# Rebalancing the first stage's engines: norm means moved to ScalarE, softplus log add moved to VectorE, routing count, B/C store, decays and first scatter rescheduled, an Exp table preload in each round

A Trainium2 kernel in raw Bass, reviewed for correctness before it was run.

## The reference

~~~python
import numpy as np
import jax
import jax.numpy as jnp
def _softmax(x, axis=-1):
    return jax.nn.softmax(x, axis=axis)
def _gelu(x):
    return jax.nn.gelu(x, approximate=True)
def _silu(x):
    return jax.nn.silu(x)
def _sigmoid(x):
    return jax.nn.sigmoid(x)
def _layernorm(x, axis=-1, eps=1e-05):
    m = jnp.mean(x, axis=axis, keepdims=True)
    v = jnp.var(x, axis=axis, keepdims=True)
    return (x - m) / jnp.sqrt(v + eps)
def _scatter_add(tgt, idx, src, axis=0):
    return tgt.at[idx].add(src)
def _segment_sum(src, seg, n):
    return jax.ops.segment_sum(src, seg, n)
kernel_name = 'mk_seq_postln_d1_jaxref_r4_309a5f'
def setup_inputs(seed: int=0):
    np.random.seed(seed)
    _w = jnp.asarray
    def _L0_attn_setup():
        import jax, jax.numpy as jnp
        import numpy as np
        D_MODEL, D_STATE, D_CONV = (256, 16, 4)
        B_, L_ = (4, 512)
        LN_EPS = 1e-05
        def _silu(v):
            return v * jax.nn.sigmoid(v)
        def _mamba_fwd(x, in_proj_w, in_proj_b, conv_w, conv_b, bc_w, bc_b, dt_w, dt_b, A_log, D, out_w, out_b, ln_g, ln_b):
            b, l, d = x.shape
            x_proj = x @ in_proj_w.T + in_proj_b
            x_ssm, x_gate = jnp.split(x_proj, 2, axis=-1)
            xc = lax.conv_general_dilated(x_ssm.transpose(0, 2, 1), conv_w, window_strides=(1,), padding=[(D_CONV - 1, 0)], feature_group_count=d, dimension_numbers=('NCH', 'OIH', 'NCH'))
            x_conv = _silu((xc + conv_b[None, :, None]).transpose(0, 2, 1))
            BC = x_conv @ bc_w.T + bc_b
            Bm, Cm = jnp.split(BC, 2, axis=-1)
            dt = jax.nn.softplus(x_conv @ dt_w.T + dt_b)
            A = -jnp.exp(A_log)
            def step(h, inp):
                xt, dtt, Bt, Ct = inp
                dA = jnp.exp(dtt[:, :, None] * A)
                dB = dtt[:, :, None] * Bt[:, None, :]
                h = h * dA + dB * xt[:, :, None]
                y = jnp.einsum('bdn,bn->bd', h, Ct) + xt * D
                return (h, y)
            h0 = jnp.zeros((b, d, D_STATE), x.dtype)
            xs = (x_conv.transpose(1, 0, 2), dt.transpose(1, 0, 2), Bm.transpose(1, 0, 2), Cm.transpose(1, 0, 2))
            _, ys = lax.scan(step, h0, xs)
            y = ys.transpose(1, 0, 2)
            y = y * _silu(x_gate)
            out = y @ out_w.T + out_b
            z = out + x
            mu = jnp.mean(z, axis=-1, keepdims=True)
            var = jnp.var(z, axis=-1, keepdims=True)
            return (z - mu) * jax.lax.rsqrt(var + LN_EPS) * ln_g + ln_b
        from jax import lax
        key = jax.random.key(seed)
        ks = jax.random.split(key, 16)
        s = 0.02
        return {'x': jax.random.normal(ks[0], (B_, L_, D_MODEL), jnp.float32), 'in_proj_w': jax.random.normal(ks[1], (2 * D_MODEL, D_MODEL), jnp.float32) * s, 'in_proj_b': jnp.zeros((2 * D_MODEL,), jnp.float32), 'conv_w': jax.random.normal(ks[2], (D_MODEL, 1, D_CONV), jnp.float32) * s, 'conv_b': jnp.zeros((D_MODEL,), jnp.float32), 'bc_w': jax.random.normal(ks[3], (2 * D_STATE, D_MODEL), jnp.float32) * s, 'bc_b': jnp.zeros((2 * D_STATE,), jnp.float32), 'dt_w': jax.random.normal(ks[4], (D_MODEL, D_MODEL), jnp.float32) * s, 'dt_b': jnp.zeros((D_MODEL,), jnp.float32), 'A_log': jax.random.normal(ks[5], (D_MODEL, D_STATE), jnp.float32), 'D': jnp.ones((D_MODEL,), jnp.float32), 'out_w': jax.random.normal(ks[6], (D_MODEL, D_MODEL), jnp.float32) * s, 'out_b': jnp.zeros((D_MODEL,), jnp.float32), 'ln_g': jnp.ones((D_MODEL,), jnp.float32), 'ln_b': jnp.zeros((D_MODEL,), jnp.float32)}
    _L0_attn_in = _L0_attn_setup()
    def _L0_ffn_setup():
        import jax, jax.numpy as jnp
        import numpy as np
        SWIGLU_ALPHA = 1.702
        SWIGLU_LIMIT = 7.0
        TOP_K = 4
        key = jax.random.key(seed)
        k = jax.random.split(key, 5)
        B, S, D, E, I = (2, 256, 256, 8, 512)
        return {'hidden_states': jax.random.normal(k[0], (B, S, D), dtype=jnp.float32), 'router_weight': jax.random.normal(k[1], (E, D), dtype=jnp.float32) * 0.02, 'router_bias': jnp.zeros((E,), dtype=jnp.float32), 'gate_up_proj': jax.random.normal(k[2], (E, 2 * I, D), dtype=jnp.float32) * 0.02, 'gate_up_proj_bias': jnp.zeros((E, 2 * I), dtype=jnp.float32), 'down_proj': jax.random.normal(k[3], (E, D, I), dtype=jnp.float32) * 0.02, 'down_proj_bias': jnp.zeros((E, D), dtype=jnp.float32)}
    _L0_ffn_in = _L0_ffn_setup()
    _d = {'L0_attn_x': _L0_attn_in['x'], 'L0_attn_in_proj_w': _L0_attn_in['in_proj_w'], 'L0_attn_in_proj_b': _L0_attn_in['in_proj_b'], 'L0_attn_conv_w': _L0_attn_in['conv_w'], 'L0_attn_conv_b': _L0_attn_in['conv_b'], 'L0_attn_bc_w': _L0_attn_in['bc_w'], 'L0_attn_bc_b': _L0_attn_in['bc_b'], 'L0_attn_dt_w': _L0_attn_in['dt_w'], 'L0_attn_dt_b': _L0_attn_in['dt_b'], 'L0_attn_A_log': _L0_attn_in['A_log'], 'L0_attn_D': _L0_attn_in['D'], 'L0_attn_out_w': _L0_attn_in['out_w'], 'L0_attn_out_b': _L0_attn_in['out_b'], 'L0_attn_ln_g': _L0_attn_in['ln_g'], 'L0_attn_ln_b': _L0_attn_in['ln_b'], 'L0_ffn_router_weight': _L0_ffn_in['router_weight'], 'L0_ffn_router_bias': _L0_ffn_in['router_bias'], 'L0_ffn_gate_up_proj': _L0_ffn_in['gate_up_proj'], 'L0_ffn_gate_up_proj_bias': _L0_ffn_in['gate_up_proj_bias'], 'L0_ffn_down_proj': _L0_ffn_in['down_proj'], 'L0_ffn_down_proj_bias': _L0_ffn_in['down_proj_bias']}
    _x0 = _d['L0_attn_x']
    _d['L0_attn_x'] = jax.random.normal(jax.random.fold_in(jax.random.key(seed), 1), (8, 512, 256), dtype=_x0.dtype)
    del _x0
    return _d
def reference(L0_attn_x, L0_attn_in_proj_w, L0_attn_in_proj_b, L0_attn_conv_w, L0_attn_conv_b, L0_attn_bc_w, L0_attn_bc_b, L0_attn_dt_w, L0_attn_dt_b, L0_attn_A_log, L0_attn_D, L0_attn_out_w, L0_attn_out_b, L0_attn_ln_g, L0_attn_ln_b, L0_ffn_router_weight, L0_ffn_router_bias, L0_ffn_gate_up_proj, L0_ffn_gate_up_proj_bias, L0_ffn_down_proj, L0_ffn_down_proj_bias):
    def _L0_attn_ref(x, in_proj_w, in_proj_b, conv_w, conv_b, bc_w, bc_b, dt_w, dt_b, A_log, D, out_w, out_b, ln_g, ln_b):
        import jax, jax.numpy as jnp
        import numpy as np
        D_MODEL, D_STATE, D_CONV = (256, 16, 4)
        B_, L_ = (4, 512)
        LN_EPS = 1e-05
        def _silu(v):
            return v * jax.nn.sigmoid(v)
        def _mamba_fwd(x, in_proj_w, in_proj_b, conv_w, conv_b, bc_w, bc_b, dt_w, dt_b, A_log, D, out_w, out_b, ln_g, ln_b):
            b, l, d = x.shape
            x_proj = x @ in_proj_w.T + in_proj_b
            x_ssm, x_gate = jnp.split(x_proj, 2, axis=-1)
            xc = lax.conv_general_dilated(x_ssm.transpose(0, 2, 1), conv_w, window_strides=(1,), padding=[(D_CONV - 1, 0)], feature_group_count=d, dimension_numbers=('NCH', 'OIH', 'NCH'))
            x_conv = _silu((xc + conv_b[None, :, None]).transpose(0, 2, 1))
            BC = x_conv @ bc_w.T + bc_b
            Bm, Cm = jnp.split(BC, 2, axis=-1)
            dt = jax.nn.softplus(x_conv @ dt_w.T + dt_b)
            A = -jnp.exp(A_log)
            def step(h, inp):
                xt, dtt, Bt, Ct = inp
                dA = jnp.exp(dtt[:, :, None] * A)
                dB = dtt[:, :, None] * Bt[:, None, :]
                h = h * dA + dB * xt[:, :, None]
                y = jnp.einsum('bdn,bn->bd', h, Ct) + xt * D
                return (h, y)
            h0 = jnp.zeros((b, d, D_STATE), x.dtype)
            xs = (x_conv.transpose(1, 0, 2), dt.transpose(1, 0, 2), Bm.transpose(1, 0, 2), Cm.transpose(1, 0, 2))
            _, ys = lax.scan(step, h0, xs)
            y = ys.transpose(1, 0, 2)
            y = y * _silu(x_gate)
            out = y @ out_w.T + out_b
            z = out + x
            mu = jnp.mean(z, axis=-1, keepdims=True)
            var = jnp.var(z, axis=-1, keepdims=True)
            return (z - mu) * jax.lax.rsqrt(var + LN_EPS) * ln_g + ln_b
        from jax import lax
        return _mamba_fwd(x, in_proj_w, in_proj_b, conv_w, conv_b, bc_w, bc_b, dt_w, dt_b, A_log, D, out_w, out_b, ln_g, ln_b)
    def _L0_ffn_ref(hidden_states, router_weight, router_bias, gate_up_proj, gate_up_proj_bias, down_proj, down_proj_bias):
        import jax, jax.numpy as jnp
        import numpy as np
        SWIGLU_ALPHA = 1.702
        SWIGLU_LIMIT = 7.0
        TOP_K = 4
        B, S, D = hidden_states.shape
        E = router_weight.shape[0]
        x = hidden_states.reshape(-1, D)
        N = x.shape[0]
        logits = x @ router_weight.T + router_bias
        topk_logits, topk_idx = jax.lax.top_k(logits, TOP_K)
        topk_w = jax.nn.softmax(topk_logits.astype(jnp.float32), axis=-1)
        combine = jnp.zeros((N, E), dtype=jnp.float32)
        combine = combine.at[jnp.arange(N)[:, None], topk_idx].set(topk_w)
        gate_up = jnp.einsum('nd,ejd->nej', x, gate_up_proj) + gate_up_proj_bias
        gate, up = jnp.split(gate_up, 2, axis=-1)
        gate = jnp.minimum(gate, SWIGLU_LIMIT)
        up = jnp.clip(up, -SWIGLU_LIMIT, SWIGLU_LIMIT)
        act = (up + 1.0) * gate * jax.nn.sigmoid(SWIGLU_ALPHA * gate)
        out = jnp.einsum('nei,edi->ned', act, down_proj) + down_proj_bias
        y = jnp.einsum('ned,ne->nd', out, combine.astype(out.dtype))
        return y.reshape(B, S, D)
    x = L0_attn_x
    x = _layernorm(x + _L0_attn_ref(x, L0_attn_in_proj_w, L0_attn_in_proj_b, L0_attn_conv_w, L0_attn_conv_b, L0_attn_bc_w, L0_attn_bc_b, L0_attn_dt_w, L0_attn_dt_b, L0_attn_A_log, L0_attn_D, L0_attn_out_w, L0_attn_out_b, L0_attn_ln_g, L0_attn_ln_b), axis=-1)
    x = _layernorm(x + _L0_ffn_ref(x, L0_ffn_router_weight, L0_ffn_router_bias, L0_ffn_gate_up_proj, L0_ffn_gate_up_proj_bias, L0_ffn_down_proj, L0_ffn_down_proj_bias), axis=-1)
    return x
_drawn_inputs = setup_inputs
def setup_inputs(seed=0):
    import zlib
    import numpy as np
    out = dict(_drawn_inputs(seed))
    spreads = {'L0_attn_in_proj_b': (0.0, 0.8),
     'L0_attn_conv_b': (0.0, 0.8),
     'L0_attn_bc_b': (0.0, 0.8),
     'L0_attn_dt_b': (0.0, 0.8),
     'L0_attn_D': (1.0, 0.6),
     'L0_attn_out_b': (0.0, 0.1),
     'L0_attn_ln_g': (1.0, 0.2),
     'L0_attn_ln_b': (0.0, 0.1),
     'L0_ffn_router_bias': (0.0, 0.323),
     'L0_ffn_gate_up_proj_bias': (0.0, 0.574),
     'L0_ffn_down_proj_bias': (0.0, 0.1)}
    factors = {'L0_attn_in_proj_w': 8.0,
     'L0_attn_conv_w': 8.0,
     'L0_attn_bc_w': 8.0,
     'L0_attn_dt_w': 8.0,
     'L0_attn_A_log': 8.0,
     'L0_attn_out_w': 8.0}
    for name, (base, spread) in spreads.items():
        noise = np.random.default_rng([zlib.crc32(name.encode()), seed]).standard_normal(out[name].shape)
        drawn = base * np.exp(spread * noise) if base else spread * noise
        out[name] = jnp.asarray(drawn.astype(out[name].dtype))
    for name, factor in factors.items():
        out[name] = (out[name] * factor).astype(out[name].dtype)
    return out
~~~

## The kernel before

This version passed the check below.

Parts that the change does not touch are left out, as marked.

~~~python
from contextlib import ExitStack
import numpy as np
import concourse.bass as bass
from concourse import mybir
F32 = mybir.dt.float32
F32R = mybir.dt.float32r
BF16 = mybir.dt.bfloat16
U32 = mybir.dt.uint32
I32 = mybir.dt.int32
ALU = mybir.AluOpType
ACT = mybir.ActivationFunctionType
AX = mybir.AxisListType
P = 128
SEQS, LEN, D = 8, 512, 256
TOKENS = SEQS * LEN
STATE, TAPS = 16, 4
HALVES = D // P
CHPG = P // STATE
GROUPS = D // CHPG
SLOTS = STATE
TT = LEN // P
EPS = 1e-5
E, TOPK, INNER = 8, 4, 512
ALPHA, LIMIT = 1.702, 7.0
TOP = ALPHA * LIMIT / (1.0 + float(np.exp(-ALPHA * LIMIT)))
TILE = 512
SUBS = TILE // P
ROW = 272
COL_TOKEN, COL_WEIGHT = D, D + 1
QUEUE = TOKENS + TILE
CH = INNER // P
KD = D // P
W_GU, W_D, W_B = KD * 2 * INNER, CH * D, 2 * CH + D
W_ALL = W_GU + W_D + W_B
# ... lines 35 to 42 left out
class Round:
    FIRST, LAST = -1, SEQS + 1
# ... lines 45 to 53 left out
    def blocks(self):
        d, a, c = self.d, self.a, self.c
        scanning, over = d and self.b, d and not self.b
        return (["tr0", "tr1", "rt"] * d + ["in0", "in1"] * a + ["cnt"] * scanning + ["o0", "o1"] * c + ["cnt"] * over
                + ["cv0", "cv1", "dt0", "dt1", "bc", "in2", "in3"] * a)
    def block(self, name):
        start = sum(len(Round(Seq(0, i), i).blocks()) for i in range(Round.FIRST, self.like))
        k = start + self.blocks().index(name)
        return k % 2, k // 2 + 1
ROUNDS = [Round(Seq(0, i), i) for i in range(Round.FIRST, Round.LAST + 1)]
# ... lines 64 to 81 left out
EARLY, EARLY_SEQS = 4, 5
assert EARLY_SEQS * LEN * TOPK - E * (TILE - 1) > (EARLY - 1) * TILE
TILES = TOKENS * TOPK // TILE + E
PLANNED = TILES + 2
CONSTANTS = constants()
# ... lines 87 to 105 left out
NW = 2 * D + D + D + 2 * STATE
FIRST_SMALL = (("ident", P), ("rate", GROUPS), ("b_bc", 2), ("b_or_c", 2), ("b_in", 4), ("b_conv", HALVES),
               ("b_dt", HALVES), ("skip", HALVES), ("taps", HALVES, TAPS))
SMALL = FIRST_SMALL + (("wr", KD, E), ("lower", E, E), ("upper", E, E), ("slot", TOPK, E), ("queue", E),
# ... lines 110 to 113 left out
def build(nc, ctx, ins, out):
    def sem(name):
        return ctx.enter_context(nc.semaphore(name))
    def sb(name, *shape, dt=F32, at=ctx):
        return at.enter_context(nc.sbuf_tensor(name, [P, *shape], dt))
# ... lines 119 to 123 left out
    def ps(name, cols, at=ctx):
        return at.enter_context(nc.psum_tensor(name, [P, cols], F32))
    queues = nc.dram_tensor("queues", [E * QUEUE + TILE, ROW], F32).ap()
    total = nc.dram_tensor("total", [TOKENS + TILE, D], F32).ap()
    bc_rows = nc.dram_tensor("bc_rows", [2, STATE, 2, LEN], F32).ap()
    GU = KD * 2 * INNER
    NWE = GU + CH * D
# ... lines 131 to 140 left out
    FIRST_COLS = sum(int(np.prod(shape)) for _, *shape in FIRST_SMALL)
# ... lines 142 to 153 left out
    expo = sb("expo", HALVES, LEN)
    rest = sb("rest", HALVES, LEN)
    lg = sb("lg", TT, E)
    rank = sb("rank", TT, E)
# ... lines 158 to 163 left out
    spot_sum = sb("spot_sum", TT, TOPK)
    index = [sb(f"index{i}", TT * TOPK, dt=U32) for i in range(2)]
    used_i = sb("used_i", E, dt=I32)
    one = ctx.enter_context(ExitStack())
    IN, DT_, OUT, BC = 0, 2 * D, 3 * D, 4 * D
# ... lines 169 to 176 left out
    A = KD * LEN
# ... lines 178 to 182 left out
    RING, AHEAD = 4, 6
    SKEW = 14
# ... lines 185 to 200 left out
    z = sb("z", TT, D, at=one)
    row_sum = sb("row_sum", 2, TT, at=one)
    var = sb("var", 2, TT, at=one)
    squares = sb("squares", TT, D, dt=BF16, at=one)
    neg_mean = sb("neg_mean", 2, TT, at=one)
    neg_16th = sb("neg_16th", 2, TT, at=one)
    norm_c = sb("norm_c", 3, TT, at=one)
    rstd = sb("rstd", 2, TT, at=one)
    x1t = sb("x1t", KD, LEN, at=one)
    logp = x1t
    cmp = sb("cmp", TT, E, E, at=one)
    last_stats = sb("last_stats", TT, 6, at=one)
# ... lines 213 to 222 left out
    bank_full = [sem(f"bank_full{i}") for i in range(2)]
    bank_read = [sem(f"bank_read{i}") for i in range(2)]
    s_silu, s_exp, s_log, s_sg, s_rest, s_sum, s_dt, s_u = (
        sem(n) for n in ("s_silu", "s_exp", "s_log", "s_sg", "s_rest", "s_sum", "s_dt", "s_u"))
    s_put = [sem(f"s_put{i}") for i in range(2)]
    s_rep = [sem(f"s_rep{i}") for i in range(RING)]
    s_order, s_decay, s_bu, s_state, s_read, s_added = (
        sem(n) for n in ("s_order", "s_decay", "s_bu", "s_state", "s_read", "s_added"))
    s_y = sem("s_y")
    s_mean, s_var, s_eps, s_pow, s_rstd = (sem(n) for n in ("s_mean", "s_var", "s_eps", "s_pow", "s_rstd"))
    s_normed1, s_scaled, s_x1 = (sem(n) for n in ("s_normed1", "s_scaled", "s_x1"))
    s_offset, s_t, s_less = sem("s_offset"), sem("s_t"), sem("s_less")
# ... lines 235 to 241 left out
    s_total = [sem(f"s_total{i}") for i in range(2)]
    s_residual = sem("s_residual")
    ROUTE_STEPS = 12
    SMALLEST = 2.0 ** -126
    WARM = 12
# ... lines 247 to 251 left out
    FIRST_SETUP, SETUP = 16 * len(first_loads), 16 * len(loads)
    def after(eng, s, n):
        if not isinstance(n, int) or n > 0:
            eng.wait_ge(s, n)
    PAIRS = SLOTS // 2
# ... lines 257 to 267 left out
    def full(eng, r, name):
        bank, n = r.block(name)
        eng.wait_ge(bank_full[bank], n)
        return p_bank[bank], bank_read[bank]
    c_tile, past = part(flat(expo[:, :, :]), 0, PLANNED, E), part(flat(expo[:, :, :]), PLANNED * E, 2, PLANNED, E)
    t_expert, t_start, t_row, t_valid = (rest[:, 0, PLANNED * i:PLANNED * (i + 1)] for i in range(4))
    one_row, used, full_e, early_upto, early_first, tiles_e, done, upto, first, start_e = (
        rest[:, 1, E * i:E * (i + 1)] for i in range(10))
    pairs_f = rest[:, 1, 10 * E:10 * E + 1]
    pone.close()
    one.close()
# ... lines 279 to 306 left out
    ADDS = 16 * SUBS
    LAG = 2
# ... lines 309 to 368 left out
    def copy_weights(act, t, part):
# ... lines 370 to 372 left out
        if part == 2:
            after(act, s_down, CH * (t.n - 1))
        at = slice(part * GU // 2, (part + 1) * GU // 2) if part < 2 else slice(GU, NWE)
        act.activation(wh[t.p][:, at], raw_w[t.p][:, at], ACT.Copy).then_inc(s_wh, 1)
    def rest_of_weights(dve, t, part):
        dve.wait_ge(s_wh, 3 * t.n + 1 + part)
        if part == 0:
            after(dve, s_gu, CH * (t.n - 1))
        if part == 2:
            after(dve, s_down, CH * (t.n - 1))
        at = slice(part * GU // 2, (part + 1) * GU // 2) if part < 2 else slice(GU, NWE)
        last = dve.tensor_tensor(wl[t.p][:, at], raw_w[t.p][:, at], wh[t.p][:, at].bitcast(F32), ALU.subtract)
        if part > 0:
# ... lines 386 to 393 left out
    AHEAD_OF_LOOP = CH
# ... lines 395 to 407 left out
    def read_gate(act, t, i):
# ... lines 409 to 412 left out
        after(act, s_a, n - 1)
        act.activation(gate_v[i % 2][:, :], p_g[i % 2][:, :], ACT.Silu, bias=bias[t.p][:, 0, i:i + 1], scale=ALPHA)
    def read_up(act, t, i):
        act.activation(up_v[i % 2][:, :], p_up[i % 2][:, :], ACT.Identity, bias=bias[t.p][:, 1, i:i + 1])\
# ... lines 417 to 426 left out
    def copy_product(act, t, i):
        n = CH * t.n + i
        act.wait_ge(s_a, n + 1)
        after(act, s_down, n - CH + 1)
        act.activation(ah[:, i, :], a_v[i % 2][:, :], ACT.Copy).then_inc(s_ah, 1)
    def copy_tile(act, t, k):
        act.wait_ge(s_tr, KD * t.n + k + 1)
        if k == 0:
            after(act, s_gu, CH * (t.n - 1))
        act.activation(xh[t.p][:, k, :], p_x[k][:, :], ACT.Copy).then_inc(s_xh, 1)
    def rest_of_tile(dve, t, k):
        dve.wait_ge(s_xh, KD * t.n + k + 1)
# ... lines 439 to 469 left out
    def pe_stage1(pe):
# ... lines 471 to 488 left out
        def block(r, name):
            bank, n = r.block(name)
            after(pe, bank_read[bank], n - 1)
            return p_bank[bank], bank_full[bank]
        def product(out, weight, rhs, stop=True):
# ... lines 494 to 503 left out
        def convolve(r, h, some):
            if r.like == Round.FIRST:
                pe.wait_ge(s_set_dve, 2)
            if 0 in some:
                bank, _ = block(r, f"cv{h}")
                src, n = r.block(f"in{h}")
                pe.wait_ge(bank_read[src], n)
            b, _ = r.block(f"cv{h}")
            for j in some:
# ... lines 513 to 552 left out
        def route(r):
            bank, done = block(r, "rt")
            for k in range(KD):
                src, n = r.block(f"tr{k}")
                pe.wait_ge(bank_read[src], n)
            for t in range(TT):
                for k in range(KD):
# ... lines 560 to 573 left out
        for r in ROUNDS:
            for t in range(SLOTS):
# ... lines 576 to 580 left out
                if t < 2 and r.c:
                    sum_states(r.s.at(-1), SLOTS - 2 + t)
                if r.d and t == 0 and r.like != SEQS:
                    transpose_rows(r, 0)
                    transpose_rows(r, 1)
                if r.last and t == 0:
                    up_projection(pe, Seq(0, 0), CH - 1)
                if r.d and t == 1:
                    route(r)
                if r.a and t == 2:
                    project(r, 0)
                    project(r, 1)
                if r.d and r.b and t == 3:
                    count(r)
                if r.c and t == 3:
                    project_out(r, 0)
                    project_out(r, 1)
                if r.like == SEQS and t == 4:
                    for i in range(AHEAD_OF_LOOP - 1):
                        if i == 2:
                            count(r)
                        up_projection(pe, Seq(0, 0), i)
                if r.last and t == 4:
                    count(r)
                if r.a and t == 4:
# ... lines 606 to 623 left out
    def act_stage1(act):
        first, second = Seq(0, 0), Seq(0, 1)
        def load_table(func):
            act.activation(table[:, :], table[:, :], func).then_inc(s_table, 1)
        act.wait_ge(s_set_dve, 1)
        load_table(ACT.Silu)
        act.wait_ge(s_first, FIRST_SETUP)
        def rate_rows():
            act.wait_ge(s_order, 1)
            for h in range(HALVES):
                last = act.activation(rate_t[0:STATE, h, :], p_y[h][0:STATE, 0:P], ACT.Copy)
            last.then_inc(s_set_act, 1)
        def rate_exp():
            act.wait_ge(s_order, 2)
            act.activation(flat(rate[:, :, :]), p_u[:, 0:GROUPS], ACT.Exp).then_inc(s_set_act, 1)
        def store_in(r, m):
            s = r.s.at(1)
            bank, done = full(act, r, f"in{m}")
            if m == 2:
                after(act, s_y, s.n - 1)
            to = xpad[:, m, TAPS - 1:TAPS - 1 + LEN] if m < 2 else sg[s.p][:, m - 2, :]
            act.activation(to, bank[:, :], ACT.Identity, bias=b_in[:, m:m + 1]).then_inc(done, 1)
        def store_conv(r, h):
            s = r.s.at(1)
            bank, done = full(act, r, f"cv{h}")
            after(act, s_added, SLOTS * (s.n - 2) + 1)
            func = ACT.Silu if r.like == Round.FIRST else ACT.Identity
            act.activation(xc[s.p][:, h, :], bank[:, :], func, bias=b_conv[:, h:h + 1]).then_inc(done, 1)
        def silu(r):
            s = r.s.at(1)
            for name in ("cv0", "cv1"):
                bank, n = r.block(name)
                act.wait_ge(bank_read[bank], n)
            if r.like == Round.FIRST:
                act.activation(table[:, :], table[:, :], ACT.Copy).then_inc(s_silu, 1)
            else:
                act.activation(flat(xc[s.p][:, :, :]), flat(xc[s.p][:, :, :]), ACT.Silu).then_inc(s_silu, 1)
        def silu_gate(r):
            s = r.s.at(1)
            for name in ("in2", "in3"):
                bank, n = r.block(name)
                act.wait_ge(bank_read[bank], n)
            act.activation(flat(sg[s.p][:, :, :]), flat(sg[s.p][:, :, :]), ACT.Silu).then_inc(s_sg, 1)
        def store_dt(r, h):
            bank, done = full(act, r, f"dt{h}")
            if h == 0 and r.b:
                act.wait_ge(s_dt, r.s.n + 1)
            act.activation(relu[:, h, :], bank[:, :], ACT.Relu, bias=b_dt[:, h:h + 1])
            act.activation(expo[:, h, :], bank[:, :], ACT.Abs, bias=b_dt[:, h:h + 1]).then_inc(done, 1)
        def softplus_exp(r):
            s = r.s.at(1)
            bank, n = r.block("dt1")
            act.wait_ge(bank_read[bank], n)
            act.activation(flat(expo[:, :, :]), flat(expo[:, :, :]), ACT.Exp, scale=-1.0).then_inc(s_exp, 1)
            act.wait_ge(s_exp, s.n + 1)
            act.activation(flat(rest[:, :, :]), flat(expo[:, :, :]), ACT.Identity, bias=1.0).then_inc(s_t, 1)
            if r.like > Round.FIRST:
                act.wait_ge(s_t, s.n + 1)
                act.activation(flat(rest[:, :, :]), flat(rest[:, :, :]), ACT.Identity, bias=1.0, scale=-1.0).then_inc(s_less, 1)
        def softplus_log(r):
            if r.d:
                full(act, r, "rt")
            act.activation(flat(logp[:, :, :]), flat(expo[:, :, :]), ACT.Ln, bias=1.0).then_inc(s_log, 1)
        def store_bc(r):
            s = r.s.at(1)
            bank, done = full(act, r, "bc")
            if r.b:
# ... lines 691 to 695 left out
        def decays(s, t):
# ... lines 697 to 699 left out
            for h in range(HALVES):
                act.activation(decay[(SLOTS * s.n + t) % AHEAD][:, h, 1:LEN], dt[s.p][:, h, 1:LEN], ACT.Exp, scale=rate[:, h, t:t + 1])\
                   .then_inc(s_decay, 1)
        def load_x(r):
            s = r.s
            after(act, s_residual, s.n)
            act.dma_start(x[:, :, :], ins["x"][bass.ds(s.n, 1), :, :].rearrange("s (t p) d -> (s p) t d", p=P))\
               .then_inc(s_x, 16)
        def start_total(r):
            s = r.s.at(-1)
            act.wait_ge(s_x1, s.n + 1)
            act.dma_start(total_rows[bass.ds(s.n, 1), :, :, :].rearrange("s p t d -> (s p) t d"),
                          rows[s.p][:, :, 0:D]).then_inc(s_total[s.p], 16)
        def take_out(r, b):
            bank, done = full(act, r, f"o{b}")
            for i in range(2):
                t = 2 * b + i
                last = act.activation(z[:, t, :], bank[:, i * D:(i + 1) * D], ACT.Copy, accum_out=row_sum[:, 0, t:t + 1])
            last.then_inc(done, 1)
        def variance(s, which):
            act.wait_ge(s_mean, 2 * s.n + which + 1)
            for t in range(TT):
                last = act.activation(squares[:, t, :], z[:, t, :], ACT.Square, bias=neg_16th[:, which, t:t + 1],
                                      scale=1.0 / 16, accum_out=var[:, which, t:t + 1])
            last.then_inc(s_var, 1)
        def apply_norm(s, which, to, done):
            act.wait_ge(s_rstd, 2 * s.n + which + 1)
            for t in range(TT):
                last = act.activation(to[:, t, 0:D], z[:, t, :], ACT.Identity, bias=neg_mean[:, which, t:t + 1],
                                      scale=rstd[:, which, t:t + 1])
            last.then_inc(done, 1)
        def second_norm(r):
            s = r.s.at(-1)
            after(act, s_left, s.n)
            apply_norm(s, 1, rows[s.p], s_x1)
        def store_x1t(r, k):
            bank, done = full(act, r, f"tr{k}")
            act.wait_ge(s_sum, SEQS if not r.a else r.s.n + 1)
            act.activation(x1t[:, k, :], bank[:, :], ACT.Copy).then_inc(done, 1)
        def router_exp(r):
            s = r.s.at(-2)
            act.wait_ge(s_rexp, 2 * s.n + 1)
            act.activation(flat(ex[:, :, :]), flat(ex[:, :, :]), ACT.Exp).then_inc(s_rexp, 1)
        DECAYS = {0: (2,), 1: (3,), 2: (4, 5), 3: (6,), 4: (7, 8), 5: (9,), 6: (10,), 7: (11,), 8: (12,), 10: (13,),
                  12: (14,), 13: (15,)}
        for r in ROUNDS:
            for t in range(SLOTS):
                if r.like == SEQS and t == 3:
                    act.wait_ge(s_y, SEQS)
                    for k in range(KD):
                        copy_tile(act, first, k)
                if r.last and t == 3:
                    copy_product(act, first, 0)
                    copy_product(act, first, 1)
                    for i in (2, 3):
                        read_gate(act, first, i)
                        read_up(act, first, i)
                    for k in range(KD):
                        copy_tile(act, second, k)
                    copy_product(act, first, 2)
                if r.d and t == 3:
                    router_exp(r)
                if r.a and t == 7:
                    store_conv(r, 1)
                    silu(r)
                    if r.like == Round.FIRST:
                        act.wait_ge(s_silu, 1)
                        load_table(ACT.Exp)
                if r.a and t == 9:
                    softplus_exp(r)
                    if r.like == Round.FIRST:
                        softplus_log(r)
                        rate_exp()
                if r.a and t in (11, 12):
                    store_in(r, t - 9)
                if r.b and t == 7:
                    silu_gate(ROUNDS[ROUNDS.index(r) - 1])
                if r.like == Round.FIRST and t == SLOTS - 1:
                    act.wait_ge(s_set_dve, SET_DVE)
                    for i in range(2):
                        decays(r.s.at(1), i)
                if r.b:
                    for i in DECAYS.get(t, ()):
                        decays(r.s, i)
                if r.next_b and r.b and t >= SLOTS - 2:
                    decays(r.s.at(1), t - SLOTS + 2)
                if r.a and r.b and t == 10:
                    softplus_log(r)
                if r.like == SEQS and t == 0:
# ... lines 789 to 793 left out
                if r.d and t == 0:
                    store_x1t(r, 0)
                    store_x1t(r, 1)
                if r.a and t == 2:
                    store_in(r, 0)
                    store_in(r, 1)
                if r.c and r.b and t == 4:
                    take_out(r, 0)
                    take_out(r, 1)
                if r.a and t == 5:
                    store_conv(r, 0)
                if r.c and r.b and t == 5:
                    variance(r.s.at(-1), 0)
                if r.c and r.b and t == 6:
                    apply_norm(r.s.at(-1), 0, z, s_normed1)
                if r.like == SEQS and t == 6:
                    for i in (0, 1):
                        read_gate(act, first, i)
                        read_up(act, first, i)
                    copy_weights(act, second, 0)
                if r.like == Round.FIRST and t == 7:
                    rate_rows()
                if r.a and t == 8:
                    store_dt(r, 0)
                    store_dt(r, 1)
                    store_bc(r)
                if r.c and r.b and t == 11:
                    variance(r.s.at(-1), 1)
                if r.c and r.b and t == 13:
                    second_norm(r)
                if r.b and t == 14:
                    load_x(r)
                if r.c and t == 14:
                    start_total(r)
    SET_DVE = 6
    def dve_setup(dve):
        dve.memset(squares[:, 0:2, :], 0.0)
        dve.memset(table[:, :], 0.0).then_inc(s_set_dve, 1)
        dve.wait_ge(s_first, FIRST_SETUP)
        for i in range(HALVES * TAPS):
# ... lines 834 to 849 left out
    def dve_setup_rest(dve):
        dve.memset(neg_half[:, :], -0.5)
        for i, value in enumerate((-1.0 / (16 * D), -1.0 / D, EPS)):
            dve.memset(norm_c[:, i, :], value)
        dve.tensor_copy(base[:, :], c_queue[:, :])
        dve.tensor_scalar(lower[:, :, :], lower[:, :, :], -SMALLEST, None, ALU.mult)
# ... lines 856 to 870 left out
    def dve_stage1(dve):
        dve_setup(dve)
        def softplus_rest(r):
            s = r.s.at(1)
            dve.wait_ge(s_t, s.n + 1)
            dve.scalar_tensor_tensor(flat(rest[:, :, :]), flat(rest[:, :, :]), -1.0, flat(expo[:, :, :]),
                                     ALU.add, ALU.subtract).then_inc(s_rest, 1)
        def add_log(r):
            s = r.s.at(1)
            dve.wait_ge(s_log, s.n + 1)
            dve.tensor_tensor(flat(relu[:, :, :]), flat(relu[:, :, :]), flat(logp[:, :, :]), ALU.add).then_inc(s_sum, 1)
        def scan_inputs(r):
            s = r.s.at(1)
            dve.wait_ge(s_sum, s.n + 1)
            dve.wait_ge(s_rest, s.n + 1)
            dve.tensor_tensor(flat(dt[s.p][:, :, :]), flat(relu[:, :, :]), flat(rest[:, :, :]),
                              ALU.subtract if r.like == Round.FIRST else ALU.add).then_inc(s_dt, 1)
        def drive(r):
            s = r.s.at(1)
# ... lines 890 to 915 left out
        def residual(r):
            s = r.s.at(-1)
            dve.wait_ge(s_scaled, s.n + 1)
            for t in range(TT):
                last = dve.scalar_tensor_tensor(z[:, t, :], z[:, t, :], 1.0, x[:, t, :], ALU.mult, ALU.add,
                                                accum_out=row_sum[:, 1, t:t + 1])
            last.then_inc(s_residual, 1)
        def last_moments(which, source):
            for t in range(TT):
# ... lines 925 to 934 left out
        def last_norm1(r):
# ... lines 936 to 944 left out
            for b in range(2):
                bank, n = r.block(f"o{b}")
                dve.wait_ge(bank_read[bank], n)
            dve.wait_ge(s_last_rstd, 1)
            for t in range(TT):
# ... lines 950 to 961 left out
        def rank_experts(r, steps):
# ... lines 963 to 966 left out
            b, n = r.block("rt")
            dve.wait_ge(bank_read[b], n)
            other = lg[:, :, :].unsqueeze(2).broadcast_to([P, TT, E, E])
            own = lg[:, :, :].unsqueeze(3).broadcast_to([P, TT, E, E])
# ... lines 971 to 1004 left out
        for r in ROUNDS:
            for t in range(SLOTS):
# ... lines 1007 to 1043 left out
                    make_padding(dve)
                if r.last and t == 5:
                    b, n = r.block("cnt")
                    dve.wait_ge(bank_read[b], n)
                    dve.tensor_copy(base_i[:, :], base[:, :]).then_inc(s_ends, 1)
                if r.d and t == 6:
                    weave(weigh_experts(r, route_steps), places(r, route_steps))
                    assert route_steps.k == ROUTE_STEPS
                    dve.tensor_copy(index[r.s.at(-2).p][:, :], flat(spot_sum[:, :, :])).then_inc(s_index, 1)
                if r.like == Round.FIRST and t == 10:
                    softplus_rest(r)
                    add_log(r)
                if r.a and t == 13:
                    scan_inputs(r)
                if r.like == Round.FIRST and t == 13:
                    negate_rate(dve)
                if r.c and r.b and t == 9:
                    residual(r)
                if r.a and t == SLOTS - 1:
                    drive(r)
                if r.b:
                    for h in range(HALVES):
                        scan(r.s, t, h)
        return plan_steps
    def pool_stage1(pool):
        pool.wait_ge(s_set_dve, SET_DVE)
        def read_state(s, t):
            n = SLOTS * s.n + t
            pool.wait_ge(s_state, halves_done(s, t))
            after(pool, s_added, n - 3)
            pool.tensor_tensor(read[:, t % 4, :, :], state[t % 4][:, :, :], of_state(t, 1), ALU.mult).then_inc(s_read, 1)
        def softplus_rest(r):
            s = r.s.at(1)
            pool.wait_ge(s_less, s.n)
            pool.tensor_tensor(rest[:, :, :], rest[:, :, :], expo[:, :, :], ALU.add).then_inc(s_rest, 1)
        def add_log(r):
            s = r.s.at(1)
            pool.wait_ge(s_log, s.n + 1)
            pool.wait_ge(s_rest, s.n + 1)
            pool.tensor_tensor(rest[:, :, :], rest[:, :, :], logp[:, :, :], ALU.add).then_inc(s_sum, 1)
        def mean(r, which):
            s = r.s.at(-1)
            if which == 0:
                for b in range(2):
                    bank, n = r.block(f"o{b}")
                    pool.wait_ge(bank_read[bank], n)
            else:
                pool.wait_ge(s_residual, s.n + 1)
            pool.tensor_tensor(neg_16th[:, which, :], row_sum[:, which, :], norm_c[:, 0, :], ALU.mult)
            pool.tensor_tensor(neg_mean[:, which, :], row_sum[:, which, :], norm_c[:, 1, :], ALU.mult).then_inc(s_mean, 1)
        def power(s, which):
            pool.wait_ge(s_var, 2 * s.n + which + 1)
            pool.tensor_tensor(rstd[:, which, :], var[:, which, :], norm_c[:, 2, :], ALU.add).then_inc(s_eps, 1)
            pool.wait_ge(s_eps, 2 * s.n + which + 1)
            pool.tensor_tensor(rstd[:, which, :], rstd[:, which, :], neg_half[:, :], ALU.pow).then_inc(s_pow, 1)
            pool.wait_ge(s_pow, 2 * s.n + which + 1)
            pool.tensor_tensor(neg_mean[:, which, :], neg_mean[:, which, :], rstd[:, which, :], ALU.mult)\
                .then_inc(s_rstd, 1)
        def last_power(which):
            pool.wait_ge(s_last_eps, which + 1)
            pool.tensor_tensor(rstd[:, which, :], last_mv[:, which, :, 1], neg_half[:, :], ALU.pow).then_inc(s_last_rstd, 1)
        def scale(r):
            s = r.s.at(-1)
            pool.wait_ge(s_normed1, s.n + 1)
            pool.tensor_tensor(z[:, :, :], z[:, :, :], ln_g[:, :].unsqueeze(1).broadcast_to([P, TT, D]), ALU.mult)\
                .then_inc(s_scaled, 1)
        def add_offset(r):
            s = r.s.at(-1)
            pool.wait_ge(s_x, 16 * (s.n + 1))
            pool.tensor_tensor(x[:, :, :], x[:, :, :], ln_b[:, :].unsqueeze(1).broadcast_to([P, TT, D]), ALU.add)\
                .then_inc(s_offset, 1)
        def scatter(s, some):
            if 0 in some:
                pool.wait_ge(s_index, s.n + 1)
                after(pool, s_scrap, s.n)
                pool.tensor_tensor(scrap[:, 1:2], neg_half[:, 0:1], neg_half[:, 0:1], ALU.mult).then_inc(s_scrap, 1)
            for i in some:
                pool.indirect_dma_start(queues, bass.IndirectOffsetOnAxis(ap=index[s.p][:, i:i + 1], axis=0),
                                        rows[s.p][:, i // TOPK, :], None).then_inc(s_scat[s.p], 16)
        SCATTERS = {8: (0,), 9: (1, 2), 10: (3,), 13: (4,)}
        BEHIND_DRIVE = (5, 6)
        NEXT_TO_LAST = {8: (0,), 9: (1, 2), 10: (3,), 11: (4, 5), 12: (6,)}
        LAST_SCATTERS = {13: range(TT * TOPK)}
        LATE_SCATTERS = {2: (7, 8, 9), 3: (10,), 4: (11, 12), 5: (13,), 6: (14, 15)}
        def while_scanning(r, t):
            pool.wait_ge(s_bu, halves_done(r.s, t))
            if r.d and t == 2:
                pool.wait_ge(s_rexp, 2 * r.s.at(-2).n + 1)
            if r.like == SEQS - 1 and t == 2:
                pool.wait_ge(s_tables, 1)
            if r.d and t == 6:
                pool.wait_ge(s_index, r.s.at(-2).n + 1)
            if r.c and t == 9:
                pool.wait_ge(s_residual, r.s.at(-1).n + 1)
            if r.a and t == 13:
                pool.wait_ge(s_dt, r.s.at(1).n + 1)
# ... lines 1140 to 1144 left out
            pool.wait_ge(s_total[s.p], 16 * (s.use + 1))
            pool.wait_ge(s_left, s.n + 1)
            pool.tensor_tensor(scrap[:, 2:3], neg_half[:, 0:1], neg_half[:, 0:1], ALU.mult).then_inc(s_left, 1)
        for r in ROUNDS:
            for t in range(SLOTS):
                scatters = NEXT_TO_LAST if r.like == SEQS - 1 else SCATTERS
                if r.d and r.b and t in scatters:
                    scatter(r.s.at(-2), scatters[t])
                if r.like == SEQS and t in LAST_SCATTERS:
                    scatter(r.s.at(-2), LAST_SCATTERS[t])
                if r.e and r.b and t in LATE_SCATTERS:
                    scatter(r.s.at(-3), LATE_SCATTERS[t])
                if r.c and r.b and t == 5:
                    mean(r, 0)
                if r.b:
                    while_scanning(r, t)
                if t == 0 and r.c:
                    read_state(r.s.at(-1), SLOTS - 1)
                if t > 0 and r.b:
                    read_state(r.s, t - 1)
                if r.a and r.b and t == 11:
                    softplus_rest(r)
                if r.a and r.b and t == 12:
                    add_log(r)
                if r.d and r.a and t == SLOTS - 1:
                    scatter(r.s.at(-2), BEHIND_DRIVE)
                if r.e and not r.last and t == 9:
                    release_rows(r)
                if r.c and t == 0:
                    add_offset(r)
                if r.like == SEQS and t == 0:
                    scatter(r.s.at(-3), range(7, 14))
                    last_power(0)
                    scatter(r.s.at(-3), range(14, TT * TOPK))
                    last_power(1)
                if r.c and r.b and t == 6:
                    power(r.s.at(-1), 0)
                if r.c and r.b and t == 7:
                    scale(r)
                if r.c and r.b and t == 10:
                    mean(r, 1)
                if r.c and r.b and t == 12:
                    power(r.s.at(-1), 1)
            if r.last:
                scatter(r.s.at(-2), range(TT * TOPK // 2))
        def scatter_rest():
            scatter(ROUNDS[-1].s.at(-2), range(TT * TOPK // 2, TT * TOPK))
        return scatter_rest
    def sp_stage1(sp):
        def load_sequence(r):
            s = r.s.at(1)
            if r.like > Round.FIRST:
                bank, n = Round(r.s.at(-1), r.like - 1).block("in3")
# ... lines 1198 to 1200 left out
        def put(r):
            s = r.s.at(1)
            after(sp, s_read, SLOTS * (s.n - 1))
            bank, n = r.block("bc")
            sp.wait_ge(bank_read[bank], n)
            sp.dma_start(bc_rows[s.p, :, :, :].rearrange("n i l -> i n l"), bc_out[0:2 * STATE, :]).then_inc(s_put[s.p], 16)
        def replicate(s, pair):
# ... lines 1208 to 1242 left out
    def has_earlier(t):
        return not isinstance(t.half, int) or t.n > 0
    def pe_stage2(pe):
        ends = []
        def down_projection(t, i):
            n = CH * t.n + i
            if i == 0:
                if not has_earlier(t):
                    for name in ("rt", "cnt"):
                        bank, k = Round(Seq(0, Round.LAST), Round.LAST).block(name)
                        pe.wait_ge(bank_read[bank], k)
                pe.wait_ge(s_wl, 2 * t.n + 2)
                after(pe, s_o, 2 * t.n)
# ... lines 1256 to 1278 left out
    def act_stage2(act):
        ends = []
        def copy_share(t, expert):
            act.wait_ge(s_rows[t.p], 16 * (t.use + 1))
            act.activation(share[t.p][:, :], xq[t.p][:, :, bass.ds(expert + COL_WEIGHT, 1)].rearrange("p a b -> p (a b)"),
                           ACT.Copy).then_inc(s_share, 1)
        def weigh_output(t):
            act.wait_ge(s_share, t.n + 1)
            for a in range(SUBS):
                if a % 2 == 0:
                    act.wait_ge(s_o, 2 * t.n + a // 2 + 1)
                last = act.activation(o_v[t.p][:, a, :], o_v[t.p][:, a, :], ACT.Copy, scale=share[t.p][:, a:a + 1])
            last.then_inc(s_scaled_o, 1)
        for t in tiles(act, ends):
            later = has_earlier(t)
            expert = act.value_load(expert_i[0:1, bass.ds(t.n, 1)], min_val=0, max_val=E - 1)
            for i in range(CH):
                if later:
                    copy_product(act, t.at(-1) if i == 0 else t, (i - 1) % CH)
                if later or i >= AHEAD_OF_LOOP:
                    read_gate(act, t, i)
# ... lines 1300 to 1379 left out
    def sp_stage2(sp):
# ... lines 1381 to 1384 left out
        def scattered(seqs):
            for i in range(2):
                sp.wait_ge(s_scat[i], 16 * TT * TOPK * ((seqs + 1 - i) // 2))
        bank, n = ROUNDS[SEQS - 1].block("in3")
        sp.wait_ge(bank_read[bank], n)
        sp.wait_ge(s_tables, 1)
        load_weights(sp, Seq(0, 0))
# ... lines 1392 to 1442 left out
    with nc.Block() as block:
# ... lines 1444 to 1475 left out
        def _(act):
            for s in range(SEQS):
                act.wait_ge(s_rstd3, s + 1)
                for t in range(TT):
                    last = act.activation(sums[s][:, t, :], sums[s][:, t, :], ACT.Identity,
                                          bias=neg_mean3[:, s, t:t + 1], scale=rstd3[:, s, t:t + 1])
                last.then_inc(s_normed, 1)
def kernel(**inputs):
    import concourse.bacc as bacc
    from concourse.bass_utils import run_bass_kernel_spmd
    i = {k.split("_", 2)[2] if k.startswith("L0_attn") else k[3:]: np.asarray(v) for k, v in inputs.items()}
    x = np.ascontiguousarray(i["x"])
    def cols(v):
# ... lines 1489 to 1491 left out
    small = {
# ... lines 1493 to 1499 left out
        "b_bc": np.ascontiguousarray(np.tile(i["bc_b"].reshape(2, STATE), (1, CHPG)).T),
# ... lines 1501 to 1520 left out
    ins = {k: nc.dram_tensor(f"in_{k}", a.shape, mybir.dt.from_np(a.dtype), kind="ExternalInput").ap()
           for k, a in arrays.items()}
    out = nc.dram_tensor("out", (SEQS, LEN, D), F32, kind="ExternalOutput").ap()
# ... lines 1524 to 1527 left out
~~~

## The change

The change takes work off the GpSimd queue in the scan stage. ScalarE computes the negated means just before the variance that uses them, and VectorE adds the softplus log just before it forms `dt`. ScalarE does both Silu calls of a round back to back and then preloads the Exp table with a dummy activation, with the decay schedule shifted around that block. The routing count, the B/C store and the first scatter also move to slots meant to shorten waits.

~~~diff
--- before.py
+++ after.py
@@ -589,9 +589,9 @@
                     route(r)
                 if r.a and t == 2:
                     project(r, 0)
                     project(r, 1)
-                if r.d and r.b and t == 3:
+                if r.d and r.b and t == 2:
                     count(r)
                 if r.c and t == 3:
                     project_out(r, 0)
                     project_out(r, 1)
@@ -674,8 +674,9 @@
             s = r.s.at(1)
             bank, n = r.block("dt1")
             act.wait_ge(bank_read[bank], n)
             act.activation(flat(expo[:, :, :]), flat(expo[:, :, :]), ACT.Exp, scale=-1.0).then_inc(s_exp, 1)
+            store_bc(r)
             act.wait_ge(s_exp, s.n + 1)
             act.activation(flat(rest[:, :, :]), flat(expo[:, :, :]), ACT.Identity, bias=1.0).then_inc(s_t, 1)
             if r.like > Round.FIRST:
                 act.wait_ge(s_t, s.n + 1)
@@ -715,9 +716,18 @@
             for i in range(2):
                 t = 2 * b + i
                 last = act.activation(z[:, t, :], bank[:, i * D:(i + 1) * D], ACT.Copy, accum_out=row_sum[:, 0, t:t + 1])
             last.then_inc(done, 1)
-        def variance(s, which):
+        def variance(r, which):
+            s = r.s.at(-1)
+            if which == 0:
+                for b in range(2):
+                    bank, n = r.block(f"o{b}")
+                    act.wait_ge(bank_read[bank], n)
+            else:
+                act.wait_ge(s_residual, s.n + 1)
+            act.activation(neg_16th[:, which, :], row_sum[:, which, :], ACT.Copy, scale=-1.0 / (16 * D))
+            act.activation(neg_mean[:, which, :], row_sum[:, which, :], ACT.Copy, scale=-1.0 / D).then_inc(s_mean, 1)
             act.wait_ge(s_mean, 2 * s.n + which + 1)
             for t in range(TT):
                 last = act.activation(squares[:, t, :], z[:, t, :], ACT.Square, bias=neg_16th[:, which, t:t + 1],
                                       scale=1.0 / 16, accum_out=var[:, which, t:t + 1])
@@ -739,9 +749,9 @@
         def router_exp(r):
             s = r.s.at(-2)
             act.wait_ge(s_rexp, 2 * s.n + 1)
             act.activation(flat(ex[:, :, :]), flat(ex[:, :, :]), ACT.Exp).then_inc(s_rexp, 1)
-        DECAYS = {0: (2,), 1: (3,), 2: (4, 5), 3: (6,), 4: (7, 8), 5: (9,), 6: (10,), 7: (11,), 8: (12,), 10: (13,),
+        DECAYS = {0: (2,), 1: (3,), 2: (4, 5), 3: (6,), 4: (7, 8), 5: (9, 10), 6: (11,), 9: (12,), 10: (13,),
                   12: (14,), 13: (15,)}
         for r in ROUNDS:
             for t in range(SLOTS):
                 if r.like == SEQS and t == 3:
@@ -761,20 +771,23 @@
                     router_exp(r)
                 if r.a and t == 7:
                     store_conv(r, 1)
                     silu(r)
+                    if r.b:
+                        silu_gate(ROUNDS[ROUNDS.index(r) - 1])
+                        load_table(ACT.Exp)
                     if r.like == Round.FIRST:
                         act.wait_ge(s_silu, 1)
                         load_table(ACT.Exp)
+                if r.b and not r.a and t == 7:
+                    silu_gate(ROUNDS[ROUNDS.index(r) - 1])
                 if r.a and t == 9:
                     softplus_exp(r)
                     if r.like == Round.FIRST:
                         softplus_log(r)
                         rate_exp()
                 if r.a and t in (11, 12):
                     store_in(r, t - 9)
-                if r.b and t == 7:
-                    silu_gate(ROUNDS[ROUNDS.index(r) - 1])
                 if r.like == Round.FIRST and t == SLOTS - 1:
                     act.wait_ge(s_set_dve, SET_DVE)
                     for i in range(2):
                         decays(r.s.at(1), i)
@@ -802,9 +815,9 @@
                     take_out(r, 1)
                 if r.a and t == 5:
                     store_conv(r, 0)
                 if r.c and r.b and t == 5:
-                    variance(r.s.at(-1), 0)
+                    variance(r, 0)
                 if r.c and r.b and t == 6:
                     apply_norm(r.s.at(-1), 0, z, s_normed1)
                 if r.like == SEQS and t == 6:
                     for i in (0, 1):
@@ -815,11 +828,10 @@
                     rate_rows()
                 if r.a and t == 8:
                     store_dt(r, 0)
                     store_dt(r, 1)
-                    store_bc(r)
                 if r.c and r.b and t == 11:
-                    variance(r.s.at(-1), 1)
+                    variance(r, 1)
                 if r.c and r.b and t == 13:
                     second_norm(r)
                 if r.b and t == 14:
                     load_x(r)
@@ -1052,8 +1064,10 @@
                     dve.tensor_copy(index[r.s.at(-2).p][:, :], flat(spot_sum[:, :, :])).then_inc(s_index, 1)
                 if r.like == Round.FIRST and t == 10:
                     softplus_rest(r)
                     add_log(r)
+                if r.a and r.b and t == 13:
+                    add_log(r)
                 if r.a and t == 13:
                     scan_inputs(r)
                 if r.like == Round.FIRST and t == 13:
                     negate_rate(dve)
@@ -1075,23 +1089,8 @@
         def softplus_rest(r):
             s = r.s.at(1)
             pool.wait_ge(s_less, s.n)
             pool.tensor_tensor(rest[:, :, :], rest[:, :, :], expo[:, :, :], ALU.add).then_inc(s_rest, 1)
-        def add_log(r):
-            s = r.s.at(1)
-            pool.wait_ge(s_log, s.n + 1)
-            pool.wait_ge(s_rest, s.n + 1)
-            pool.tensor_tensor(rest[:, :, :], rest[:, :, :], logp[:, :, :], ALU.add).then_inc(s_sum, 1)
-        def mean(r, which):
-            s = r.s.at(-1)
-            if which == 0:
-                for b in range(2):
-                    bank, n = r.block(f"o{b}")
-                    pool.wait_ge(bank_read[bank], n)
-            else:
-                pool.wait_ge(s_residual, s.n + 1)
-            pool.tensor_tensor(neg_16th[:, which, :], row_sum[:, which, :], norm_c[:, 0, :], ALU.mult)
-            pool.tensor_tensor(neg_mean[:, which, :], row_sum[:, which, :], norm_c[:, 1, :], ALU.mult).then_inc(s_mean, 1)
         def power(s, which):
             pool.wait_ge(s_var, 2 * s.n + which + 1)
             pool.tensor_tensor(rstd[:, which, :], var[:, which, :], norm_c[:, 2, :], ALU.add).then_inc(s_eps, 1)
             pool.wait_ge(s_eps, 2 * s.n + which + 1)
@@ -1119,11 +1118,12 @@
                 pool.tensor_tensor(scrap[:, 1:2], neg_half[:, 0:1], neg_half[:, 0:1], ALU.mult).then_inc(s_scrap, 1)
             for i in some:
                 pool.indirect_dma_start(queues, bass.IndirectOffsetOnAxis(ap=index[s.p][:, i:i + 1], axis=0),
                                         rows[s.p][:, i // TOPK, :], None).then_inc(s_scat[s.p], 16)
-        SCATTERS = {8: (0,), 9: (1, 2), 10: (3,), 13: (4,)}
+        BEHIND_READ = (0,)
+        SCATTERS = {9: (1, 2), 10: (3,), 13: (4,)}
         BEHIND_DRIVE = (5, 6)
-        NEXT_TO_LAST = {8: (0,), 9: (1, 2), 10: (3,), 11: (4, 5), 12: (6,)}
+        NEXT_TO_LAST = {9: (1, 2), 10: (3,), 11: (4, 5), 12: (6,)}
         LAST_SCATTERS = {13: range(TT * TOPK)}
         LATE_SCATTERS = {2: (7, 8, 9), 3: (10,), 4: (11, 12), 5: (13,), 6: (14, 15)}
         def while_scanning(r, t):
             pool.wait_ge(s_bu, halves_done(r.s, t))
@@ -1153,20 +1153,18 @@
                 if r.like == SEQS and t in LAST_SCATTERS:
                     scatter(r.s.at(-2), LAST_SCATTERS[t])
                 if r.e and r.b and t in LATE_SCATTERS:
                     scatter(r.s.at(-3), LATE_SCATTERS[t])
-                if r.c and r.b and t == 5:
-                    mean(r, 0)
                 if r.b:
                     while_scanning(r, t)
                 if t == 0 and r.c:
                     read_state(r.s.at(-1), SLOTS - 1)
                 if t > 0 and r.b:
                     read_state(r.s, t - 1)
-                if r.a and r.b and t == 11:
+                if r.a and r.b and t == 10:
                     softplus_rest(r)
-                if r.a and r.b and t == 12:
-                    add_log(r)
+                if r.d and r.b and t == 8:
+                    scatter(r.s.at(-2), BEHIND_READ)
                 if r.d and r.a and t == SLOTS - 1:
                     scatter(r.s.at(-2), BEHIND_DRIVE)
                 if r.e and not r.last and t == 9:
                     release_rows(r)
@@ -1180,10 +1178,8 @@
                 if r.c and r.b and t == 6:
                     power(r.s.at(-1), 0)
                 if r.c and r.b and t == 7:
                     scale(r)
-                if r.c and r.b and t == 10:
-                    mean(r, 1)
                 if r.c and r.b and t == 12:
                     power(r.s.at(-1), 1)
             if r.last:
                 scatter(r.s.at(-2), range(TT * TOPK // 2))
~~~

## The check

The check is the build for the chip, then a run in the instruction-level simulator with its race detector on. The run must end, and the outputs must be finite and agree with the reference within bounds. The ways it can end:

A. it passes
B. a data race: two accesses to the same memory (SBUF, PSUM or DRAM) that nothing orders, a PSUM bank conflict among them
C. a semaphore race: a wait that different increments can meet, or an increment or clear that is not ordered with a wait and can change what the wait sees
D. deadlock or hang: instructions wait on each other for ever, whether the build finds the cycle, the simulator stops, or the run times out
E. NaN or inf turns up in an output or on the way
F. wrong values: finite, but they differ from the reference by more than the check allows
G. a read of memory that was never written or still holds another tile's data, or an access out of bounds
H. the build refuses the kernel: no space, an operand or instruction that the hardware rules do not allow, or a check of the builder such as low-precision accumulation
I. the chip stops the program with an error

## The review, before the run

**PSUM banks.** `count(r)` now runs at `t == 2`, after both `project` calls and before `project_out`. That is still the order in `blocks()`: in0, in1, cnt, o0, o1. In rounds 2 to 6 its bank was last used by in0, which ScalarE reads in its own slot 2. The count needs VectorE's ranking, which must precede the slot-6 weave. VectorE can reach that point with PE held here, because the decay and state rings are far enough ahead. The ranking code is not shown, so a little doubt remains.

`store_bc` moves behind the Exp in `softplus_exp`, which runs once in every `r.a` round including the first. The bc block is still read after dt1 and before in3, and the counts are unchanged.

**Means on ScalarE.** For `which == 0` it waits for its own `bank_read` of o0 and o1, so `row_sum` has landed. For `which == 1` it waits for `s_residual`. `s_mean` rises once per call and is waited at `2 * s.n + which + 1` before the biases are read. The scales -1/(16·256) and -1/256 match the old constants.

The next write to `neg_mean` follows a ScalarE wait on `s_rstd`. The next write to `row_sum[:, 1]` follows `s_normed1` and `s_scaled`. Both are safe.

**Softplus.** VectorE's `add_log` waits for `s_log`, adds into `relu` and raises `s_sum`. `scan_inputs` waits for `s_sum` and `s_rest`, then adds `rest`, which no longer contains the log. The sum is therefore right. `store_dt` waits for `s_dt` before it overwrites `relu` or `expo`, and `store_x1t` waits for `s_sum` before it overwrites `logp`.

**Decays.** Slots 2 to 15 all still appear exactly once. With six buffers, decay 10 at slot 5 needs scan 4, decay 11 needs scan 5, and decay 12 at slot 9 needs scan 6. None depends on later ScalarE work.

**Scatter.** Index 0 still goes out once in rounds 2 to 7, before indices 1 and 2. Both slot tables drop it.

**Table preload: least trusted.** `load_table` is `act.activation(table[:, :], table[:, :], func)`. It works in place, so each call feeds on the previous result. VectorE sets `table` to 0, the Silu call keeps 0, and the first round's Copy keeps 0. The old kernel then ran Exp once in these rounds and left 1.

The new `load_table(ACT.Exp)` sits under `if r.a and t == 7` and `if r.b`, so it runs in rounds 0 to 6:

- round 0: exp(1) = 2.718
- round 1: exp(2.718) = 15.15
- round 2: exp(15.15) ≈ 3.8e6
- round 3: exp(3.8e6) overflows fp32 to inf

Rounds 4 to 6 keep inf. Nothing shown resets `table` between rounds. The Trainium skill's page on ScalarE activation LUTs says that +Inf into Exp gives +Inf, so later calls do not recover.

No visible arithmetic reads `table`, so the real output should stay right. A run that insists on finite values along the way still stops at round 3. A run that looks only at the outputs would pass. Ordering on `table` is fine: ScalarE waits on several later completions of its own between two calls. The extra `s_table` increments meet no visible exact wait.

The old kernel's visible arithmetic gives no infinities: softplus uses exp(-|x|), decays have negative exponents, and masks use 2^-126. Nothing there suggests that infinities on the way were tolerated.

A 0.24, B 0.05, C 0.02, D 0.05, E 0.59, F 0.02, G 0.01, H 0.02, I 0.00

Forecast: E

## The result

The version produced NaN or inf.

~~~text
NonfiniteError: dt.float32@table_set:[[1, 128], [1, 1]]_acted has 128 nonfinite elements, 100%
~~~

## The repair

A later version passed the same check. Against the failing version:

~~~diff
--- before.py
+++ after.py
@@ -618,19 +618,19 @@
                 if r.a and t in (10, 11):
                     project(r, t - 8)
                 if t >= 2 and r.b:
                     if t == 2 and r.like == 0:
                         pe.wait_ge(s_set_dve, SET_DVE)
                     sum_states(r.s, t - 2)
     def act_stage1(act):
         first, second = Seq(0, 0), Seq(0, 1)
         def load_table(func):
-            act.activation(table[:, :], table[:, :], func).then_inc(s_table, 1)
+            act.activation(table[:, :], table[:, :], func, scale=0.0).then_inc(s_table, 1)
         act.wait_ge(s_set_dve, 1)
         load_table(ACT.Silu)
         act.wait_ge(s_first, FIRST_SETUP)
         def rate_rows():
             act.wait_ge(s_order, 1)
             for h in range(HALVES):
                 last = act.activation(rate_t[0:STATE, h, :], p_y[h][0:STATE, 0:P], ACT.Copy)
             last.then_inc(s_set_act, 1)
         def rate_exp():
~~~

## Why

**The fault.** The helper that preloads an activation table works in place: `act.activation(table[:, :], table[:, :], func).then_inc(s_table, 1)`. Each call therefore takes the previous call's result as its input. The old schedule got away with this because the visible code called Exp through it only once, in the first round.

The change adds `load_table(ACT.Exp)` under `if r.a and t == 7` and `if r.b`. That makes it one call in every round that both scans and prepares a next sequence, rounds 0 to 6 by the schedule's names.

The value in `table` follows from the code shown:

- `dve.memset(table[:, :], 0.0)` gives 0.
- `load_table(ACT.Silu)` gives silu(0) = 0.
- The first round's `ACT.Copy` of `table` onto itself keeps 0.
- The first round's `load_table(ACT.Exp)` gives exp(0) = 1.
- Round 0 gives exp(1) ≈ 2.718.
- Round 1 gives exp(2.718) ≈ 15.15.
- Round 2 gives exp(15.15) ≈ 3.8e6.
- Round 3 asks for exp(3.8e6). fp32 overflows for inputs above about 88.7, so the result is inf.

All 128 partitions start from the same memset and undergo the same steps, so they overflow together. That fits the message: `dt.float32@table_set:[[1, 128], [1, 1]]_acted has 128 nonfinite elements, 100%`. The pattern is 128 partitions of one element, the output of an activation. The complaint is about an intermediate tile; the message says nothing of the kernel's output.

**The repair.** It adds `scale=0.0` to that one activation. The engine then computes func(0 · table + 0). Exp gives 1 on every call and Silu gives 0, however often the helper runs. This removes the feedback between calls. It also never multiplies zero by an infinity, since no call now leaves anything but a small finite number.

It is a cure and not a way round the check: the growing value is gone, and the dummy Exp still runs at its new place in each of those rounds. It is the only line that differs from the failing version.

**What has nothing to do with it.** The means on ScalarE, the softplus add on VectorE, `count` at `t == 2`, the moved `store_bc`, the new `DECAYS` and `BEHIND_READ` all stay as they were in the version that passed. They therefore neither cause the error nor break this check.

**What is not settled.** The message names no round, so round 3 comes from arithmetic. The declaration of `table` is left out; that `table_set` is that tile is inferred from the name, the shape and the activation. Calls in left-out lines could shift the count by a step without changing the mechanism. Whether the failing version's outputs would have matched the reference was not run, though the passing repair changes nothing in any visible arithmetic on real data.

## On a chip

Probably no harm: the Trainium skill's page on ScalarE activation LUTs says +Inf into Exp gives +Inf, so if the overflowing call gives inf there, which the page does not state, `table` would just hold inf, and no visible arithmetic reads it. On that evidence only the checker objects. This rests on that page and the code shown, and no chip run is shown.

## The review in hindsight

The review named the cause and the letter. The deciding step was to treat a throwaway activation as a computation: "It works in place, so each call feeds on the previous result." It then started from the memset, followed the value call by call through 1, 2.718, 15.15 and 3.8e6, and found the overflow in round 3.

It also kept two questions apart. It saw that nothing visible reads `table`, so the outputs should stay right, and concluded that the result turned on whether non-finite values along the way are tolerated. It noted that the old kernel's visible arithmetic produces none, so its earlier pass was no evidence that they are.

The schedule moves it passed as safe are borne out for this check by the repaired version, which keeps them all and passes. No real flaw shows. The doubt it left about the ranking code behind `count` concerned lines that are left out, and that code also ran in the version that passed.

## What to carry to other kernels

When a dummy instruction such as a table preload is moved from a one-time place into a loop, follow the value it writes over every trip. An activation whose output is its own input iterates the function, and Exp started from 0 overflows fp32 on the fifth call. Cut the feedback, for instance with `scale=0.0` over a finite input, and remember that a finiteness check can stop on a scratch tile that no result depends on.
